# A change to a kernel

A Trainium2 kernel in Tile. Each change is traced through the code before it is run; then its result is given, and at the end why.

## The inputs

From the reference program:

~~~python
kernel_name = 'mk_conv_seq_d2_conv_nhwc512_17ea09'
~~~

The reference program's inputs, by name, type and shape:

~~~text
x: float32 [8, 32, 32, 512]
L0_conv_gn_scale: float32 [512]
L0_conv_gn_bias: float32 [512]
L0_conv_w_qkv: float32 [512, 1536]
L0_conv_b_qkv: float32 [1536]
L0_conv_w_out: float32 [512, 512]
L0_conv_b_out: float32 [512]
L1_conv_ln_g: float32 [512]
L1_conv_ln_b: float32 [512]
L1_conv_wq: float32 [512, 512]
L1_conv_bq: float32 [512]
L1_conv_wv: float32 [512, 512]
L1_conv_bv: float32 [512]
L1_conv_dw_w: float32 [512, 1, 7, 7]
L1_conv_dw_b: float32 [512]
L1_conv_pw_w: float32 [2, 512, 1, 1]
L1_conv_mq_w: float32 [512, 512]
L1_conv_mq_b: float32 [512]
L1_conv_mk_w: float32 [512, 512]
L1_conv_mk_b: float32 [512]
L1_conv_mv_w: float32 [512, 512]
L1_conv_mv_b: float32 [512]
L1_conv_mo_w: float32 [512, 512]
L1_conv_mo_b: float32 [512]
L1_conv_mlp_w: float32 [512, 512]
L1_conv_mlp_b: float32 [512]
~~~

## The kernel

This version passes the check below. Parts that the changes do not touch are left out, as marked.

~~~python
from contextlib import ExitStack
import concourse.bass as bass
import concourse.tile as tile
from concourse import mybir
from concourse.bass import ds, ts
from concourse.masks import make_identity
from concourse._compat import with_exitstack
F32 = mybir.dt.float32
I32 = mybir.dt.int32
AF = mybir.ActivationFunctionType
ALU = mybir.AluOpType
AX = mybir.AxisListType
PSUM = bass.MemoryType.PSUM
DRAM = bass.MemoryType.DRAM
P = 128
B = 8
H = W = 32
S = H * W
C = 512
NC = C // P
NT = S // P
QB = 512
NQB = S // QB
NQT = QB // P
NH = 8
HD = 64
NHP = NH // 2
GRP = 16
G = 16
NS = G * G
KS = 7
# ... lines 32 to 37 stand in the diff
    class Engine:
        def __init__(self, tc, engine):
            self.tc, self.engine = tc, engine
        def __getattr__(self, name):
            op = getattr(self.engine, name)
            def issue(*args, **kwargs):
# ... lines 44 to 51 left out
class Attention:
    def __init__(self, nc, ident, ps_mm, ps_sc, ps_av, work):
        self.nc, self.ident, self.work = nc, ident, work
        self.ps_mm, self.ps_sc, self.ps_av = ps_mm, ps_sc, ps_av
        self.av = self.sums = None
    def scores(self, u):
        nc, n = self.nc, u["tiles"]
        nk = 2 * QB // n
        if u["at"] == 0:
            self.sums = self.work.tile([P, NQT, 2], F32, tag="sums", name="sums", bufs=3)
        u["sums"] = self.sums
        sc = [self.ps_sc.tile([P, 2 * QB], F32, tag="sc", name="sc") for _ in range(2)]
        for i in range(n):
            for k0 in range(0, nk, QB):
                w = min(QB, nk)
                for h in range(2):
                    rows = ds(h * HD, HD)
                    nc.tensor.matmul(
                        sc[h][:, ds(i * nk + k0, w)],
                        lhsT=u["q"][rows, ts(i, P)],
                        rhs=u["k"][rows, ds(k0, w)],
# ... lines 73 to 75 left out
        nmax = [self.work.tile([P, NQT], F32, tag="nmax", name="nmax", bufs=6) for _ in range(2)]
# ... lines 77 to 91 left out
        nc, n = self.nc, u["tiles"]
# ... lines 93 to 104 left out
        nc, n = self.nc, u["tiles"]
# ... lines 106 to 126 left out
    def turn(self):
        nc = self.nc
        ps = self.ps_mm.tile([P, QB], F32, tag="mm", name="mm")
        for i in range(NQT):
            nc.tensor.transpose(ps[:, ts(i, P)], self.rep[:, ts(i, P)], self.ident)
        self.inv = self.work.tile([P, QB], F32, tag="inv", name="inv", bufs=1)
        nc.scalar.copy(self.inv, ps)
    def scale(self, out):
        self.nc.vector.tensor_tensor(out, self.av, self.inv, ALU.mult)
class MovedAttention(Attention):
# ... lines 137 to 139 left out
    def push(self, before, after, **u):
# ... lines 141 to 143 left out
        if n == 0:
            self.sq = self.work.tile([P, 2, NSQ, NT, 2, SQ], F32, tag="sq", name="sq")
# ... lines 146 to 153 left out
    def moved(self):
        et = self.work.tile([P, 2, NSQ, NT, 2, SQ], F32, tag="et", name="et")
        for s in range(NSQ):
            for r in range(NSQ):
                self.nc.sync.dma_start(
                    et[ds(s, SQ, NSQ), :, r].rearrange("p h j n q -> p h (j n q)"),
                    self.sq[ts(r, SQ), :, s].rearrange("p h j n q -> p h (j n q)"),
                )
        return et
    def part(self, et, v, half, first):
        if half == 0 and first:
            self.av = self.ps_av.tile([P, QB], F32, tag="av", name="av")
        av = self.av[:, ts(half, 2 * P)].rearrange("p (n r q) -> p r n q", n=2, q=SQ)
        for j in range(0 if first else NQT, NQT if first else NT):
# ... lines 168 to 174 stand in the diff
                )
@with_exitstack
def attention_then_deformable_attention(
    ctx: ExitStack,
    tc: tile.TileContext,
# ... lines 180 to 184 left out
    w_out: bass.AP,
# ... lines 186 to 188 left out
    wq: bass.AP,
    bq: bass.AP,
    wv: bass.AP,
    bv: bass.AP,
    dw_w: bass.AP,
# ... lines 194 to 206 left out
):
    nc = tc.nc
    x_tok = x.rearrange("b h w c -> b (h w) c")
    out_tok = out.rearrange("b h w c -> b (h w) c")
    const = ctx.enter_context(tc.tile_pool(name="const", bufs=1))
    dram = ctx.enter_context(tc.tile_pool(name="dram", bufs=1, space=DRAM))
    ps_mm = ctx.enter_context(tc.tile_pool(name="ps_mm", bufs=3, space=PSUM))
    ps_sc = ctx.enter_context(tc.tile_pool(name="ps_sc", bufs=2, space=PSUM))
# ... lines 215 to 220 left out
    hat_d = [dram.tile([P, NT, C], F32, tag=f"hat{b}", name=f"hat_d{b}") for b in range(B)]
    def mm_tile():
        return ps_mm.tile([P, QB], F32, tag="mm", name="mm")
    def by_chunk(w):
        return w.rearrange("(c p) o -> p c o", p=P)
    def load_w(pool, w, name):
        t = pool.tile([P, NC, w.shape[1]], F32, tag=name, name=name)
        nc.sync.dma_start(t, by_chunk(w))
        return t
# ... lines 230 to 238 left out
    def add_cols(dst, w, vec, on_scalar=False):
        n = dst.shape[1]
        ps = mm_tile()
        for o in range(n):
            for c in range(NC):
                nc.tensor.matmul(
                    ps[:, o : o + 1],
                    lhsT=w[:, c, ts(o, P)],
# ... lines 247 to 254 left out
        else:
            nc.vector.tensor_tensor(dst, ps[:, 0:n], dst, ALU.add)
    def add_row(pool, dst, w, vec):
        rep = pool.tile([P, NC, P], F32, tag="rep", name="rep_w", bufs=1)
        nc.vector.tensor_copy(rep, vec.unsqueeze(2).to_broadcast([P, NC, P]))
        ps = mm_tile()
        for c in range(NC):
            nc.tensor.matmul(
                ps, lhsT=rep[:, c, :], rhs=w[:, c, :], start=(c == 0), stop=(c == NC - 1)
            )
        nc.vector.tensor_tensor(dst, ps, dst, ALU.add)
    def rstd(dst, var, eps):
        nc.vector.tensor_scalar(dst, var, eps, None, ALU.add)
        nc.gpsimd.tensor_tensor(dst, dst, minus_half[:, 0 : dst.shape[1]], ALU.pow)
    def project(lhsT, rhs):
        ps = mm_tile()
        out = ps[:, 0 : rhs(0).shape[-1]]
        for c in range(NC):
            nc.tensor.matmul(out, lhsT=lhsT(c), rhs=rhs(c), start=(c == 0), stop=(c == NC - 1))
        return out
    due = []
    def at(place, step):
        due.append((place, len(due), step))
    def run_due(until):
        now = sorted(x for x in due if x[0] < until)
# ... lines 280 to 286 stand in the diff
            ps.rearrange("p (i j) -> p i j", j=W),
# ... lines 288 to 300 stand in the diff
        elif first:
            nc.vector.tensor_scalar(acc, src, tap, None, ALU.mult)
        else:
            nc.vector.scalar_tensor_tensor(acc, src, tap, acc, ALU.mult, ALU.add)
    with ExitStack() as l0:
# ... lines 306 to 323 stand in the diff
        bqkv = load_cols(wp, b_qkv, "bqkv")
# ... lines 325 to 331 stand in the diff
        gmat = wp.tile([P, P], F32, tag="gmat", name="gmat")
        nc.gpsimd.memset(gmat, 1.0 / GRP)
        g3 = gmat.rearrange("p (g c) -> p g c", c=GRP)
        ng = P // GRP
        nc.gpsimd.affine_select(
            out=g3, in_=g3, pattern=[[-GRP, ng], [0, GRP]], compare_op=ALU.is_ge,
            fill=0.0, base=0, channel_multiplier=1,
        )
        nc.gpsimd.affine_select(
            out=g3, in_=g3, pattern=[[GRP, ng], [0, GRP]], compare_op=ALU.is_ge,
            fill=0.0, base=GRP - 1, channel_multiplier=-1,
        )
        att = MovedAttention(nc, ident, ps_mm, ps_sc, ps_av, work)
        xTs, qkv = {}, {}
        def norm_steps(b, start, places):
            room = {}
            def turn(t):
                blk, i = divmod(t, NQT)
# ... lines 350 to 364 stand in the diff
                    nc.vector.bn_stats(
                        room["stats"][:, c, i, :], xTs[b, blk][:, c, ts(half, 2 * P)]
                    )
            def gather():
                mv = room["mv"] = work.tile([P, NC, 2], F32, tag="mv", name="mv")
                stats = room["stats"]
                for c in range(NC):
                    nc.vector.bn_aggr(mv[:, c, :], stats[:, c, :, :].rearrange("p s f -> p (s f)"))
            def means():
# ... lines 374 to 381 left out
                nc.vector.tensor_tensor(dev, dev, mv[:, :, 1], ALU.add)
            def deviations():
# ... lines 384 to 388 left out
                room["add"] = work.tile([P, NC], F32, tag="nadd", name="nadd")
                nc.vector.tensor_tensor(room["add"], room["mu"], room["rs"], ALU.mult)
                nc.vector.tensor_tensor(room["add"], gbi, room["add"], ALU.subtract)
            def norm(blk):
                xT, add, rs = xTs[b, blk], room["add"], room["rs"]
                for c in range(NC):
                    if b == 0:
                        nc.vector.tensor_scalar(
                            xT[:, c, :], xT[:, c, :], rs[:, c : c + 1], add[:, c : c + 1],
                            ALU.mult, ALU.add,
                        )
                    else:
                        nc.scalar.activation(
                            xT[:, c, :], xT[:, c, :], AF.Identity,
                            bias=add[:, c : c + 1], scale=rs[:, c : c + 1],
                        )
            steps = [
                *(lambda t=t: turn(t) for t in range(NT)),
                *(lambda i=i: two_tiles(i) for i in range(NT // 2)),
                gather, means, deviations,
                *(lambda blk=blk: norm(blk) for blk in range(NQB)),
            ]
            for place, what in zip(places, steps):
                at(start + place, what)
# ... lines 413 to 431 stand in the diff
                    for c in range(NC):
                        nc.tensor.matmul(
                            ps[:, ts(i, P)],
                            lhsT=xT[:, c, ts(i, P)],
# ... lines 436 to 442 stand in the diff
                for blk in range(NQB)
                for step in (
                    lambda blk=blk: rows("k", C + hp * P, kb, blk),
                    lambda blk=blk: rows("q", hp * P, qb, blk),
                    lambda blk=blk: values(blk * NQT),
                )
            ]
            for place, s in zip(places, steps):
                at(place, s)
# ... lines 452 to 480 stand in the diff
                nc.gpsimd.tensor_tensor(hat, hat, lng_row, ALU.mult)
                nc.gpsimd.tensor_tensor(hat, hat, lnb_row, ALU.add)
                to_hat.dma_start(hat_d[b][:, t, :], hat)
            for t in range(NT):
                for place, what in zip(places[t], (fetch, add, out, summed, norm)):
                    at(place, lambda t=t, what=what: what(t))
        def attention_out(attT, hp, qt, n, et, sums, room):
            blk, t = divmod(qt, NQT)
            half = t // 2
            at(n + 0.02, lambda: att.part(et, room["v"], half, True))
            at(n + 1.02, lambda: att.part(et, room["v"], half, False))
            if half == 0:
                return
            def scale():
                t = attT[hp, blk] = work.tile([P, QB], F32, tag="attT", name="attT", bufs=NQB * NHP)
                att.scale(t)
            at(n + 0.9, lambda: att.share(sums))
            at(n + 1.04, att.turn)
            at(n + 1.85, scale)
        def last_places(n, t):
            place = n + (1.1 if t < NQT else 4) + 0.05 * t
# ... lines 502 to 607 stand in the diff
                    if n % per == 0 and b > 0:
# ... lines 609 to 626 stand in the diff
                        attention_out(attT, hp, qt, n + 3, et, att.sums, t)
        out_steps(B - 1, attT, [last_places(B * per, t) for t in range(NT)], last=True)
        run_due(B * per + 100)
    with ExitStack() as l1:
        nc = tc.nc
        def pool(name, bufs=1):
            return l1.enter_context(tc.tile_pool(name=name, bufs=bufs, reuse_waits="tile"))
        cv, late, late2, first, cvhat, raw, wp = (
            pool(n) for n in ("cv", "late", "late2", "first", "cvhat", "raw", "w2")
        )
        work = pool("work1", 2)
        nc = InOrder(tc)
        wq_r = load_w(first, wq, "wq_r")
        wvk = wp.tile([P, NC, C], F32, tag="wvk", name="wvk")
        wvv = wp.tile([P, NC, C], F32, tag="wvv", name="wvv")
        wqq = wp.tile([P, NC, C], F32, tag="wqq", name="wqq")
        bqq, bvk, bvv, bv_c, bq_c, lng, lnb = (
            wp.tile([P, NC], F32, tag=n, name=n)
            for n in ("bqq", "bvk", "bvv", "bv_c", "bq_c", "lng", "lnb")
        )
        dwb = cv.tile([P, NC], F32, tag="dwb", name="dwb")
        dww = cv.tile([P, NC, KS * KS], F32, tag="dww", name="dww")
        pww = cv.tile([P, NC, 2], F32, tag="pww", name="pww")
        def load_small():
            with nc.allow_non_contiguous_dma(reason="small vectors onto partitions"):
                for t, v in (
                    (bvk, mk_b), (bv_c, bv), (bvv, mv_b), (bqq, mq_b), (bq_c, bq), (lng, ln_g),
# ... lines 654 to 656 left out
        def load_conv():
            with nc.allow_non_contiguous_dma(reason="small vectors onto partitions"):
                nc.sync.dma_start(dwb, dw_b.rearrange("(c p) -> p c", p=P))
                nc.sync.dma_start(dww, dw_w.rearrange("(c p) a u v -> p c (a u v)", p=P))
# ... lines 661 to 664 left out
        refs = cv.tile([P, 2, 2], F32, tag="refs", name="refs")
        pid = cv.tile([P, 1], I32, tag="pid", name="pid")
        rc = cv.tile([P, 2], I32, tag="rc", name="rc")
        nc.gpsimd.iota(pid, pattern=[[0, 1]], base=0, channel_multiplier=1)
        nc.vector.tensor_scalar(rc[:, 0:1], pid, 4, None, ALU.logical_shift_right)
        nc.vector.tensor_scalar(rc[:, 1:2], pid, G - 1, None, ALU.bitwise_and)
        for h in range(2):
            nc.vector.tensor_copy(refs[:, h, :], rc)
        nc.vector.tensor_scalar(refs[:, 1, 0:1], refs[:, 1, 0:1], float(P // G), None, ALU.add)
        nc.vector.tensor_scalar(refs, refs, 0.5, 2.0 / G, ALU.add, ALU.mult)
        nc.vector.tensor_scalar(refs, refs, -1.0, None, ALU.add)
        pads = [cv.tile([P, PADH, PADW], F32, tag=f"pad{i}", name=f"pad{i}") for i in range(PADS)]
        for pad in pads:
            nc.gpsimd.memset(pad, 0.0)
        att = Attention(nc, ident, ps_mm, ps_sc, ps_av, work)
        smps = {}
        def prep():
            wT = cvhat.tile([P, 2, NC, C], F32, tag="hat", name="wT")
            raws = {}
            def fetch(w, name):
                raws[name] = raw.tile([P, NC, C], F32, tag="hat", name="raw", bufs=2)
                nc.sync.dma_start(raws[name], by_chunk(w))
            def turn(w, k, m):
                ps = mm_tile()
                for c in range(NC):
                    nc.tensor.transpose(ps[:, ts(c, P)], w[:, c, ts(m, P)], ident)
                nc.scalar.copy(wT[:, k, m, :], ps)
            def product(dst, k, raw, i):
                ps = project(lambda m: wT[:, k, m, ts(i, P)], lambda m: raw[:, m, :])
                nc.scalar.copy(dst[:, i, :], ps)
            fetch(wv, "wv")
            fetch(mk_w, "mk")
# ... lines 697 to 701 left out
            fetch(mv_w, "mv")
            for name, k, dst, bias, b_in in (
                ("mk", 1, wvk, bvk, bv_c), ("mv", 1, wvv, bvv, bv_c), ("mq", 0, wqq, bqq, bq_c)
            ):
# ... lines 706 to 710 left out
                if name == "mk":
                    fetch(mq_w, "mq")
                if name == "mv":
                    load_late()
        chat, room = {}, {}
        def conv_fetch(b):
            chat[b] = cvhat.tile([P, NT, C], F32, tag="hat", name="hat")
# ... lines 718 to 723 stand in the diff
                lambda c: hat[:, par * NC + c, ts(cb, P)], lambda c: wq_r[:, c, :]
            )
        def fill_end(cb, par):
            conv_pad(pads[cb % PADS], room["ps"], bq_row, par)
# ... lines 728 to 734 stand in the diff
                nc.scalar.activation(o[:, cb, :], o[:, cb, :], AF.Gelu, bias=dwb[:, cb : cb + 1])
        def offsets(b):
            o = room[b, "o"]
            ps = mm_tile()
            for h in range(2):
                for cb in range(NC):
                    nc.tensor.matmul(
                        ps[:, ts(h, 2)], lhsT=o[:, cb, ts(h, P)], rhs=pww[:, cb, :],
                        start=(cb == 0), stop=(cb == NC - 1),
                    )
            room["th"] = cv.tile([P, 4], F32, tag="th", name="th")
# ... lines 746 to 748 left out
        def gather(b, h):
            for k in range(4):
                row = room["row", k] = cv.tile([P, C], F32, tag="row", name="row", bufs=4)
                nc.gpsimd.indirect_dma_start(
                    out=row,
# ... lines 754 to 757 left out
        def sample(b, h):
            if h == 0:
                smps[b] = cv.tile([P, 2, C], F32, tag="smp", name="smp")
            s = smps[b][:, h, :]
            for k in range(4):
                row, weight = room["row", k], room[b, "wt"][:, k, h : h + 1]
                if k == 0:
                    nc.vector.tensor_scalar(s, row, weight, None, ALU.mult)
# ... lines 766 to 773 stand in the diff
            for h in range(2):
                gather(b, h)
                sample(b, h)
        def corners(th):
            vt = nc.vector
            def small(name, dt=F32):
                return cv.tile([P, 4], dt, tag=name, name=name)
            co = small("co")
            vt.tensor_tensor(co, th, refs.rearrange("p h o -> p (h o)"), ALU.add)
            vt.tensor_scalar(co, co, 1.0, G / 2.0, ALU.add, ALU.mult)
            vt.tensor_scalar(co, co, 1.0, 0.5 * (W - 1), ALU.add, ALU.mult)
# ... lines 785 to 790 left out
            c2 = cv.tile([P, 2, 4], F32, tag="c2", name="c2")
            vt.tensor_tensor(c2[:, 0, :], cf, up, ALU.subtract)
            vt.tensor_scalar(c2[:, 1, :], c2[:, 0, :], 1.0, None, ALU.add)
            w2 = cv.tile([P, 2, 4], F32, tag="w2", name="w2")
            vt.tensor_tensor(w2[:, 1, :], co, c2[:, 0, :], ALU.subtract)
            vt.tensor_scalar(w2[:, 0, :], w2[:, 1, :], -1.0, 1.0, ALU.mult, ALU.add)
            cl = cv.tile([P, 2, 4], F32, tag="cl", name="cl")
            vt.tensor_scalar(cl, c2, 0.0, float(W - 1), ALU.max, ALU.min)
            inside = cv.tile([P, 2, 4], F32, tag="inside", name="inside")
            vt.tensor_tensor(inside, cl, c2, ALU.is_equal)
            vt.tensor_tensor(w2, w2, inside, ALU.mult)
            cl4 = cl.rearrange("p a (h o) -> p a h o", o=2)
            w4 = w2.rearrange("p a (h o) -> p a h o", o=2)
            wt = cv.tile([P, 4, 2], F32, tag="wt", name="wt")
            fi = cv.tile([P, 4, 2], F32, tag="fi", name="fi")
            for k in range(4):
                ax, ay = k % 2, k // 2
                vt.tensor_tensor(wt[:, k, :], w4[:, ax, :, 1], w4[:, ay, :, 0], ALU.mult)
                vt.scalar_tensor_tensor(
                    fi[:, k, :], cl4[:, ay, :, 0], float(W), cl4[:, ax, :, 1], ALU.mult, ALU.add
                )
            ii = cv.tile([P, 4, 2], I32, tag="ii", name="ii")
            vt.tensor_copy(ii, fi)
            return ii, wt
        hat, keys, vals, queries, attH = {}, {}, {}, {}, {}
        def fetch_hat(hi):
            hat[hi] = raw.tile([P, NC, C], F32, tag="hat", name="hat_h", bufs=2)
# ... lines 818 to 836 left out
        def back_steps(hi, start, step, tail=False):
            b, half = divmod(hi, 2)
            xs = mid[b].rearrange("(t p e) c -> e t p c", e=2, p=P)[half]
            outs = out_tok[b].rearrange("(t p e) c -> e t p c", e=2, p=P)[half]
            xr, z, zn, zT, res = {}, {}, {}, {}, {}
            def fetch(t):
                xr[t] = tmp("xr", 4)
                nc.sync.dma_start(xr[t], xs[t])
            def add(t):
                nc.gpsimd.tensor_tensor(xr[t], xr[t], bo_row, ALU.add)
            def joined(t):
                ps = project(lambda c: attH[hi][:, c, ts(t, P)], lambda c: wo[:, c, :])
                z[t] = tmp("z", 5)
                nc.vector.tensor_tensor(z[t], ps, xr[t], ALU.add)
                stats = work.tile([P, 6], F32, tag="stats", name="stats")
                mv = xr["mv", t] = work.tile([P, 3], F32, tag="mv", name="mv")
                nc.vector.bn_stats(stats, z[t])
                nc.vector.bn_aggr(mv[:, 0:2], stats)
                rstd(mv[:, 2:3], mv[:, 1:2], 1e-5)
# ... lines 856 to 866 left out
            def mlp(t):
                res["ps", t] = project(lambda c: zT[t][:, ts(c, P)], lambda c: wm[:, c, :])
            def biased(t):
                res[t] = tmp("res", 3)
                nc.vector.tensor_tensor(res[t], res["ps", t], bm_row, ALU.add)
            def gelu(t):
                nc.scalar.activation(res[t], res[t], AF.Gelu)
            def end(t):
                nc.gpsimd.tensor_tensor(res[t], res[t], z[t], ALU.add)
                nc.gpsimd.dma_start(outs[t], res[t])
            for t in range(NC):
                n, pair = start + step * t, start + step * (t - t % 2)
                places = (pair - 0.7 * step, pair + 0.05), (n + 0.46, n + 0.51), (n + 0.65, n + 0.72, n + 0.95)
                if tail:
                    places = (n - 0.7, n - 0.6), (n, n + 0.01), (n + 0.11, n + 0.12, n + 0.125)
                steps = (fetch, add), (joined, norm), (turned, mlp, biased)
                for place, what in zip(sum(places, ()), sum(steps, ())):
                    at(place, lambda t=t, what=what: what(t))
                if t % 2 == 1:
                    for what, after in ((gelu, 0.96), (end, 0.97)):
                        for i in (t - 1, t):
                            at(n + (0.13 if tail else after), lambda i=i, what=what: what(i))
        def unit_steps(n):
            hi, hp = divmod(n, NHP)
            b = hi // 2
            u = dict(tiles=NQT, at=0, v=lambda j, h: vals[b][:, j, ds((2 * hp + h) * HD, HD)])
            def scores():
                u["q"], u["k"] = queries.pop((hi, hp)), keys[b][:, hp, :]
                u["e"] = att.scores(u)
            def scale():
                if hp == 0:
                    attH[hi] = work.tile([P, NHP, QB], F32, tag="attH", name="attH")
                att.scale(attH[hi][:, hp, :])
            at(n, scores)
            at(n + 0.54, lambda: att.share(u["sums"]))
            at(n + 0.56, lambda: att.transposed(u, 0))
            at(n + 0.68, lambda: att.transposed(u, 1))
            at(n + 0.9, att.turn)
            at(n + 1.09, lambda: att.product(u))
            at(n + 1.1, scale)
# ... lines 907 to 917 stand in the diff
                for j in range(count):
                    x = j / count
                    x = 0.26 + 0.2 * x / 0.45 if x < 0.45 else 0.57 + 0.36 * (x - 0.45) / 0.55
                    places.append(n + x)
            taps = KS * KS
            return [places[i : i + taps] for i in range(0, len(places), taps)]
# ... lines 924 to 931 stand in the diff
                slots = slots[-2:] if len(slots) > 1 else [slots[0], slots[0] + 0.26]
                filled = slots[1]
                for par, place in enumerate(slots):
                    at(place, lambda b=b, cb=cb, par=par: fill(b, cb, par))
# ... lines 936 to 944 stand in the diff
            for h, (p0, p1) in enumerate(((0.8, 1.3), (1.31, 1.7))):
                at(last + p0, lambda h=h: gather(b, h))
                at(last + p1, lambda h=h: sample(b, h))
            first = 2 * NHP * b
            for hp, place in enumerate((-1.82, -1.81, 1.18, 2.18)):
                at(max(first + place, last + 2.18), lambda hp=hp: key_step(b, hp))
            for t, place in enumerate((-0.82, 0.18)):
                at(first + place, lambda t=t: value_step(b, t))
        def load_late():
            nonlocal bq_row, wo, wm, bo_row, bm_row
            bq_row = load_row(wp, bq, "bq_row")
            wo = load_w(late2, mo_w, "wo")
            wm = load_w(late2, mlp_w, "wm")
            bo_row = load_row(late, mo_b, "bo_row")
            bm_row = load_row(late2, mlp_b, "bm_row")
            load_conv()
        def rows():
            add_row(work, bo_row, wo, bvv)
            add_row(work, bm_row, wm, lnb)
        def scaled():
            for c in range(NC):
                nc.vector.tensor_scalar(wm[:, c, :], wm[:, c, :], lng[:, c : c + 1], None, ALU.mult)
# ... lines 967 to 973 stand in the diff
        for t in range(2):
            value_step(0, t)
        query_step(0, 0)
        at(0.2, rows)
        at(0.21, scaled)
# ... lines 979 to 984 stand in the diff
            if hi + 1 < 2 * B:
                back_steps(hi, NHP * (hi + 1), 1)
            else:
                back_steps(hi, NHP * (hi + 1) + 0.2, 0.1, tail=True)
        run_due(float("inf"))
# ... lines 990 to 996 left out
_OUTS = [((B, H, W, C), "float32")]
def kernel(**inputs):
# ... lines 999 to 1005 left out
    for name in _INS:
        a = _np.ascontiguousarray(inputs[name])
        arrays[f"in_{name}_dram"] = a
        args.append(nc.dram_tensor(f"in_{name}_dram", a.shape, _mybir.dt.from_np(a.dtype), kind="ExternalInput").ap())
    for i, (shape, dtype) in enumerate(_OUTS):
        dt = _mybir.dt.from_np(_np.dtype(dtype))
        args.append(nc.dram_tensor(f"out_{i}_dram", shape, dt, kind="ExternalOutput").ap())
# ... lines 1013 to 1016 left out
~~~

## The check

Each version is built for the chip and then run in the instruction-level simulator with its race detector on. The run must end, and the outputs must be finite and agree with the reference within bounds. A version can fail by a data race, a semaphore race, a deadlock, NaN or inf, wrong values, a read of memory that it has not written, or a refusal by the build. The simulator fills memory that was never written with NaN and refuses most reads of bytes that still belong to an earlier tile. Tile gives a tile its slot at its first write; tiles of one tag take their slots in the order in which the code first writes them, while other ready work may be reordered; a deadlock over slots is found when the kernel is built. The race detector takes semaphore waits and drains, with what follows from them, as order. Queue order serves between TensorE's matmuls and transposes, except in the row-tile case below; on another engine it does not order a compute instruction's write after an earlier compute instruction's read, whatever the distance. It also counts as data races, when nothing orders them, two engines on one PSUM bank and 32-partition quadrant, reads included; two matmuls from different row tiles of one tiling mode into one bank and quadrant; and two Pool instructions in which different Q7 cores both read or both write the same 16 partitions, the cores being counted from each operand's start partition. A wait on an engine's compute instruction covers its earlier compute instructions. Most reads of SBUF or PSUM bytes last written under another tensor's name are refused, padding included.

## Change 1, to the kernel above

~~~diff
--- before.py
+++ after.py
@@ -32,6 +32,7 @@
 SQ = 32
 NSQ = P // SQ
 PADS = 2
+EARLY = 6
 PADW = W + 6
 PADH = H + 5
 class InOrder:
@@ -168,7 +169,7 @@
             for h in range(2):
                 self.nc.tensor.matmul(
                     av[ds(h * HD, HD)],
-                    lhsT=v[:, j, ds(h * HD, HD)],
+                    lhsT=v[not first][:, j % NQT, ds(h * HD, HD)],
                     rhs=et[:, h, :, j],
                     start=(j == 0),
                     stop=(j == NT - 1),
@@ -280,7 +281,7 @@
         due[:] = [x for x in due if x[0] >= until]
         for x in now:
             x[2]()
-    o_first = dram.tile([P, NC, NS], F32, tag="o_first", name="o_first")
+    o_early = [dram.tile([P, NC, NS], F32, tag=f"o{b}", name=f"o_early{b}") for b in range(EARLY)]
     def conv_pad(pad, ps, bq_row, half):
         nc.vector.tensor_tensor(
             pad[:, ds(3 + half * (H // 2), H // 2), ds(3, W)],
@@ -288,13 +289,13 @@
             bq_row.rearrange("p (i j) -> p i j", j=W),
             ALU.add,
         )
-    def conv_tap(acc, pad, dww, cb, u, v, part=None):
-        tap = dww[:, cb, u * KS + v : u * KS + v + 1]
+    def conv_tap(acc, pad, dww, cb, i, first, part=None):
+        u, v = divmod(i, KS)
+        tap = dww[:, cb, i : i + 1]
         src = pad[:, ds(u, G, 2), ds(v, G, 2)]
         acc = acc.rearrange("p (i j) -> p i j", j=G)
-        first = u == 0 and v == 0
         if part is not None:
-            to = acc if first else part().rearrange("p (i j) -> p i j", j=G)
+            to = acc if first else part.rearrange("p (i j) -> p i j", j=G)
             nc.scalar.activation(to, src, AF.Copy, scale=tap)
             if not first:
                 nc.gpsimd.tensor_tensor(acc, to, acc, ALU.add)
@@ -306,18 +307,19 @@
         wp = l0.enter_context(tc.tile_pool(name="w0", bufs=1))
         work = l0.enter_context(tc.tile_pool(name="work0", bufs=2))
         nc = InOrder(tc)
-        NX = 4
+        NX = 2
         NX_T = 3
         xs = {}
         def load_x(b, t):
-            if b < B and (b, t) not in xs:
+            if b < B:
                 xs[b, t] = work.tile([P, C], F32, tag="x", name="x", bufs=NX)
                 nc.gpsimd.dma_start(xs[b, t], x_tok[b][ts(t, P), :])
         x2 = work.tile([P, NC, QB], F32, tag="xT", name="x2", bufs=NX_T)
-        for t in range(NX):
-            load_x(0, t)
-            xs[0, NX + t] = x2[:, t, :]
-            nc.sync.dma_start(xs[0, NX + t], x_tok[0][ts(NX + t, P), :])
+        for t in range(NQT):
+            xs[0, t] = work.tile([P, C], F32, tag="attT", name="x0", bufs=NQB * NHP)
+            nc.gpsimd.dma_start(xs[0, t], x_tok[0][ts(t, P), :])
+            xs[0, NQT + t] = x2[:, t, :]
+            nc.sync.dma_start(xs[0, NQT + t], x_tok[0][ts(NQT + t, P), :])
         wqkv = wp.tile([P, NC, 3 * C], F32, tag="wqkv", name="wqkv")
         gsc = load_cols(wp, gn_scale, "gsc")
         gbi = load_cols(wp, gn_bias, "gbi")
@@ -325,7 +327,11 @@
         for i in (1, 0, 2):
             nc.sync.dma_start(wqkv[:, :, ts(i, C)], by_chunk(w_qkv)[:, :, ts(i, C)])
         bout = load_row(wp, b_out, "bout")
-        wout = load_w(wp, w_out, "wout")
+        room_w = {}
+        def load_weight(w):
+            room_w["w"] = work.tile([P, NC, C], F32, tag="w", name="w", bufs=1)
+            nc.gpsimd.dma_start(room_w["w"], by_chunk(w))
+        load_weight(w_out)
         lng_row = load_row(wp, ln_g, "lng_row")
         lnb_row = load_row(wp, ln_b, "lnb_row")
         nc.vector.tensor_scalar(bqkv[:, 0:NC], bqkv[:, 0:NC], 1.0 / HD, None, ALU.mult)
@@ -350,15 +356,15 @@
                 if i == 0:
                     xTs[b, blk] = work.tile([P, NC, QB], F32, tag="xT", name="xT", bufs=NX_T)
                 if t == 0:
-                    room["stats"] = work.tile([P, NC, NT // 2, 6], F32, tag="stats", name="stats")
+                    room["stats"] = work.tile([P, NC, NT // 2, 6], F32, tag="stats", name="stats", bufs=1)
                 ps = mm_tile()
                 for c in range(NC):
                     nc.tensor.transpose(ps[:, ts(c, P)], xs[b, t][:, ts(c, P)], ident)
                 nc.scalar.copy(xTs[b, blk][:, :, ts(i, P)], ps.rearrange("p (c q) -> p c q", q=P))
-                if b > 0 or t < NX:
+                if b > 0:
                     load_x(b + (t + NX) // NT, (t + NX) % NT)
-                    if b == 0:
-                        load_x(1, t)
+                elif t < NX:
+                    load_x(1, t)
             def two_tiles(i):
                 blk, half = divmod(i, NQT // 2)
                 for c in range(NC):
@@ -413,19 +419,20 @@
         def qkv_steps(b, hp, places):
             room = qkv[b, hp] = {}
             def rows(name, w0, bias, blk):
-                if blk == 0:
+                if name == "q":
+                    out = room[name, blk] = work.tile([P, QB], F32, tag=name, name=name, bufs=3)
+                elif blk == 0:
                     room[name] = work.tile([P, S], F32, tag=name, name=name)
                 xT = xTs[b, blk]
                 ps = project(lambda c: wqkv[:, c, ds(w0, P)], lambda c: xT[:, c, :])
-                out = room[name][:, ts(blk, QB)]
                 if name == "k":
                     out = room[name].rearrange("p (s j q) -> p s j q", s=NSQ, q=SQ)
                     out, ps = out[:, :, ts(blk, NQT), :], att.by_blocks(ps)
                 scale = 1.0 if name == "k" else 1.0 / HD
                 nc.scalar.activation(out, ps, AF.Identity, bias=bias, scale=scale)
             def values(t0):
-                if t0 == 0:
-                    room["v"] = work.tile([P, NT, P], F32, tag="v", name="v")
+                v = work.tile([P, NQT, P], F32, tag="v", name="v", bufs=3)
+                room.setdefault("v", []).append(v)
                 xT = xTs[b, t0 // NQT]
                 ps = mm_tile()
                 for i in range(4):
@@ -436,7 +443,7 @@
                             rhs=wqkv[:, c, ds(2 * C + hp * P, P)],
                             start=(c == 0), stop=(c == NC - 1),
                         )
-                nc.scalar.copy(room["v"][:, t0 : t0 + 4, :], ps.rearrange("p (t o) -> p t o", o=P))
+                nc.scalar.copy(v, ps.rearrange("p (t o) -> p t o", o=P))
             kb, qb = bqkv[:, NC + hp : NC + hp + 1], bqkv[:, hp : hp + 1]
             steps = [
                 step
@@ -452,29 +459,36 @@
         def out_steps(b, attT, places, last=False):
             src = x_tok[b].rearrange("(t p) c -> p t c", p=P)
             dst = mid[b].rearrange("(t p) c -> p t c", p=P)
-            room = {}
+            room, rows = {}, {}
             to_mid, to_hat = (nc.scalar, nc.gpsimd) if last else (nc.sync, nc.sync)
+            def row(name, t):
+                k = (t if name == "xr" else NT + t) // NQT
+                if not last or k >= NX_T:
+                    return work.tile([P, C], F32, tag="xr", name=name, bufs=5)
+                if k not in rows:
+                    rows[k] = work.tile([P, NC, QB], F32, tag="xT", name="rows", bufs=NX_T)
+                return rows[k][:, t % NQT, :]
             def fetch(t):
-                room[t] = work.tile([P, C], F32, tag="xr", name="xr", bufs=6)
+                room[t] = row("xr", t)
                 nc.gpsimd.dma_start(room[t], src[:, t, :])
             def add(t):
                 nc.gpsimd.tensor_tensor(room[t], room[t], bout, ALU.add)
             def out(t):
                 room["ps", t] = project(
-                    lambda c: attT[c, t // NQT][:, ts(t % NQT, P)], lambda c: wout[:, c, :]
+                    lambda c: attT[c, t // NQT][:, ts(t % NQT, P)], lambda c: room_w["w"][:, c, :]
                 )
             def summed(t):
                 xr = room[t]
                 nc.vector.tensor_tensor(xr, room["ps", t], xr, ALU.add)
                 to_mid.dma_start(dst[:, t, :], xr)
-                stats = work.tile([P, 6], F32, tag="stats", name="stats1", bufs=2)
+                stats = work.tile([P, 6], F32, tag="stats1", name="stats1", bufs=2)
                 mv = room["mv", t] = work.tile([P, 3], F32, tag="mv1", name="mv1", bufs=3)
                 nc.vector.bn_stats(stats, xr)
                 nc.vector.bn_aggr(mv[:, 0:2], stats)
                 rstd(mv[:, 2:3], mv[:, 1:2], 1e-5)
             def norm(t):
                 xr, mv = room[t], room["mv", t]
-                hat = work.tile([P, C], F32, tag="hat", name="hat", bufs=3)
+                hat = row("hat", t)
                 nc.vector.tensor_scalar(
                     hat, xr, mv[:, 0:1], mv[:, 2:3], ALU.subtract, ALU.mult
                 )
@@ -502,106 +516,111 @@
             ready = n - 3.5 + 0.1 * t if t < 6 else place - 0.2
             added = ready + 1.3 if t < 6 else place - 0.07
             return ready, added, place, place + 0.001, place + 0.0775
-        def first_conv(n):
-            room = {"pad": {}, "o": {}}
-            def fetch():
-                room["w"] = [work.tile([P, C], F32, tag="x", name="wq_x", bufs=NX) for _ in range(NC)]
-                for c in range(NC):
-                    nc.gpsimd.dma_start(room["w"][c], by_chunk(wq)[:, c, :])
-                rest = work.tile([P, NC, QB], F32, tag="xT", name="rest_x", bufs=NX_T)
-                rest = rest.rearrange("p c q -> p (c q)")
-                room["bq"] = rest[:, 0:C]
-                nc.gpsimd.dma_start(room["bq"], bq.partition_broadcast(P))
-                room["dww"] = wp.tile([P, NC, KS * KS], F32, tag="dww_x", name="dww_x")
-                nc.gpsimd.dma_start(room["dww"], dw_w.rearrange("(c p) a u v -> p c (a u v)", p=P))
-                pad = rest[:, ds(C, PADH * PADW)]
-                nc.gpsimd.memset(pad, 0.0)
-                pad = pad.rearrange("p (i j) -> p i j", j=PADW)
-                part = work.tile([P, C], F32, tag="hat", name="part_x", bufs=3)
-                o = work.tile([P, C], F32, tag="hat", name="o_x", bufs=3)
-                room["part"] = part
-                for cb in range(2):
-                    room["pad"][cb], room["o"][cb] = pad, o[:, ts(cb, NS)]
-            def fetch2():
-                pads = wp.tile([P, NC, 3 * C], F32, tag="wqkv", name="pads_x")
-                o = pads[:, 2, :]
-                for i in range(2):
-                    pad = pads[:, i, 0 : PADH * PADW]
-                    nc.gpsimd.memset(pad, 0.0)
-                    room["pad"][2 + i] = pad.rearrange("p (i j) -> p i j", j=PADW)
-                    room["o"][2 + i] = o[:, ts(i, NS)]
-            def operand(cb):
-                room["hat", cb] = [
-                    work.tile([P, C], F32, tag="xr", name="hat_x", bufs=6) for _ in range(2)
-                ]
-                for par in range(2):
-                    nc.sync.dma_start(
-                        room["hat", cb][par].rearrange("p (t c) -> p t c", c=P),
-                        hat_d[0][:, ts(par, NC), ts(cb, P)],
-                    )
-            def fill(cb, par):
-                hat = room["hat", cb][par]
-                ps = project(lambda c: hat[:, ts(c, P)], lambda c: room["w"][c])
-                room["ps", cb, par] = ps
-            def fill_end(cb, par):
-                conv_pad(room["pad"][cb], room["ps", cb, par], room["bq"], par)
-            def tap(cb, i, part):
+        conv = {}
+        def conv_prep():
+            conv["bq"] = wp.tile([P, C], F32, tag="bq_x", name="bq_x")
+            nc.gpsimd.dma_start(conv["bq"], bq.partition_broadcast(P))
+            conv["dww"] = wp.tile([P, NC, KS * KS], F32, tag="dww_x", name="dww_x")
+            nc.gpsimd.dma_start(conv["dww"], dw_w.rearrange("(c p) a u v -> p c (a u v)", p=P))
+            conv["pad"] = wp.tile([P, PADH, PADW], F32, tag="pad_x", name="pad_x")
+            nc.gpsimd.memset(conv["pad"], 0.0)
+            conv["part"] = wp.tile([P, 2, NS], F32, tag="part_x", name="part_x")
+        def conv_chunk(b, cb, n):
+            room = {}
+            def operand():
+                room["hat"] = work.tile([P, NT, P], F32, tag="hat_x", name="hat_x", bufs=1)
+                nc.sync.dma_start(room["hat"], hat_d[b][:, :, ts(cb, P)])
+            def fill(par):
+                room["ps", par] = project(
+                    lambda c: room["hat"][:, par * NC + c, :], lambda c: room_w["w"][:, c, :]
+                )
+            def fill_end(par):
+                conv_pad(conv["pad"], room["ps", par], conv["bq"], par)
+            def tap(i, name, part):
+                first = name not in room
+                if first:
+                    room[name] = work.tile([P, NS], F32, tag=name, name=name, bufs=2 if part else 1)
                 conv_tap(
-                    room["o"][cb], room["pad"][cb], room["dww"], cb, i // KS, i % KS,
-                    (lambda: room["part"][:, ts(i % 2, NS)]) if part else None,
-                )
-            def store(cb):
-                nc.gpsimd.dma_start(o_first[:, cb, :], room["o"][cb])
-            at(n + 10.5, fetch)
-            at(n + 24, fetch2)
-            taps = KS * KS
-            for cb, start in enumerate((12.2, 22.5, 25.2, 27.2)):
-                at(n + start - 1.6, lambda cb=cb: operand(cb))
-                for par in range(2):
-                    at(n + start + par, lambda cb=cb, par=par: fill(cb, par))
-                    at(n + start + par + 0.65, lambda cb=cb, par=par: fill_end(cb, par))
-                if cb < 2:
-                    for i in range(taps):
-                        at(n + start + 1.7 + 0.18 * i, lambda cb=cb, i=i: tap(cb, i, True))
-                    at(n + start + 10.7, lambda cb=cb: store(cb))
-            for j in range(2 * taps):
-                cb, i = divmod(j, taps)
-                if j < 10:
-                    place = n + 27.9 + 0.4 * j
-                elif j < 26:
-                    place = last_places(n + per, (j - 10) // 2)[2] + 0.02
-                else:
-                    place = n + per + 12
-                at(place, lambda cb=cb + 2, i=i: tap(cb, i, False))
-            at(n + per + 13, lambda: store(2))
-            at(n + per + 13, lambda: store(3))
+                    room[name], conv["pad"], conv["dww"], cb, i, first,
+                    conv["part"][:, i % 2, :] if part else None,
+                )
+            def joined():
+                nc.gpsimd.tensor_tensor(room["oa"], room["od"], room["oa"], ALU.add)
+                nc.gpsimd.dma_start(o_early[b][:, cb, :], room["oa"])
+            starts, counts, end = conv_plan[cb]
+            at(n + starts[0] - 2.5, operand)
+            for par, place in enumerate(starts):
+                at(n + place, lambda par=par: fill(par))
+                at(n + int(place) + 0.85 + 0.03 * par, lambda par=par: fill_end(par))
+            i = 0
+            for unit, by_scalar, by_vector in counts:
+                early = by_scalar // 2
+                for k in range(by_scalar):
+                    place = 0.05 + 0.01 * k if k < early else 0.9 + 0.01 * k
+                    at(n + unit + place, lambda i=i: tap(i, "oa", True))
+                    i += 1
+                for k in range(by_vector):
+                    place = 0.86 + 0.01 * k if unit != end else 0.1 + 0.01 * k
+                    at(n + unit + place, lambda i=i: tap(i, "od", False))
+                    i += 1
+            assert i == KS * KS
+            at(n + end + 0.84, joined)
+        conv_plan = [
+            ((24.3, 25.3),
+             ((26, 3, 2), (27, 4, 2), (28, 6, 3), (29, 6, 3), (30, 6, 2), (31, 6, 2), (32, 3, 1)), 32),
+            ((32.3, 32.6),
+             ((33, 6, 2), (34, 6, 2), (35, 4, 0), (36, 6, 3), (37, 4, 0), (38, 5, 0), (39, 4, 0),
+              (40, 5, 2)), 41),
+            ((41.3, 41.6),
+             ((42, 6, 3), (43, 5, 1), (44, 6, 3), (45, 5, 1), (46, 5, 1), (47, 4, 0), (48, 6, 3)), 49),
+            ((49.3, 49.6),
+             ((50, 6, 2), (51, 6, 3), (52, 6, 3), (53, 5, 2), (54, 4, 1), (55, 4, 1), (56, 4, 2)), 56),
+        ]
         per = NHP * NT
+        first_places = [
+            (-1, -1, 1.3, -1, 0.3, 2.3),
+            (2.3, 5.3, 9.3, 3.3, 10.3, 12.3),
+            (13.3, 15.3, 16.3, 14.3, 17.3, 18.3),
+            (19.3, 20.3, 21.3, 22.3, 24.3, 26.3),
+        ]
         pair_places = [
-            (-5.7, -3.7, -1.7, -4.7, -2.7, -0.7),
-            (2.3, 5.3, 9.3, 3.3, 10.6, 12.3),
-            (13.3, 15.3, 16.3, 14.3, 17.3, 18.3),
-            (19.3, 20.3, 21.3, 22.3, 24.3, 25.3),
+            (-5.7, -2.7, -1.7, -3.7, -0.7, 2.3),
+            (4.3, 1.3, 10.3, 6.6, 9.2, 11.6),
+            (12.3, 14.6, 17.2, 13.6, 18.3, 19.3),
+            (20.3, 20.6, 21.3, 22.3, 23.3, 27.3),
         ]
-        last_pair = (19.3, 20.3, 21.3, 22.3, 23.3, 23.6)
         norm_places = [
-            *(18.6, 19.6, 20.6, 21.6, 22.4, 22.5, 23.3, 23.4),
-            *(20.85, 21.86, 22.86, 23.95),
+            *(4.4, 8.4, 12.4, 16.4, 21.4, 22.4, 22.5, 23.4),
+            *(9.85, 17.86, 22.86, 23.95),
             *(24.9, 24.96, 25.25, 25.85, 26.85),
         ]
-        out_places = [0.3, 1.3, 4.3, 6.3, 7.3, 8.3, 10.3, 11.3]
+        out_places = [3.3, 5.3, 6.3, 7.3, 11.3, 13.3, 14.3, 15.3]
         norm_steps(0, -100, norm_places)
-        at(5.4, lambda: add_row(work, bout, wout, bqkv[:, 2 * NC : 3 * NC]))
-        qkv_steps(0, 0, (-1, -1, 1.3, -1, 0.3, 2.3))
+        at(5.4, lambda: add_row(work, bout, room_w["w"], bqkv[:, 2 * NC : 3 * NC]))
+        qkv_steps(0, 0, first_places[0])
+        at(3.5, conv_prep)
         run_due(0)
         attT = {}
         for b in range(B):
             first = b * per
             for hp in range(1, NHP):
-                places = pair_places[hp] if b + 1 < B or hp + 1 < NHP else last_pair
-                qkv_steps(b, hp, [first + p for p in places])
+                places = first_places if b == 0 else pair_places
+                qkv_steps(b, hp, [first + p for p in places[hp]])
             if b + 1 < B:
                 norm_steps(b + 1, first, norm_places)
                 qkv_steps(b + 1, 0, [first + per + p for p in pair_places[0]])
+            if b > 0:
+                chunks = [(b - 2, cb) for cb in range(1, NC)] + [(b - 1, 0)]
+                if b == 1:
+                    at(first + 15.6, lambda: load_weight(wq))
+                else:
+                    for place, w in ((0.95, w_out), (7.6, wq), (9.95, w_out), (15.6, wq)):
+                        at(first + place, lambda w=w: load_weight(w))
+                for i, cb in chunks:
+                    if 0 <= i < EARLY:
+                        conv_chunk(i, cb, first - per if cb else first)
+                if b + 1 == B:
+                    at(first + 17.9, lambda: load_weight(w_out))
             for hp in range(NHP):
                 for qt in range(NT):
                     n = first + hp * NT + qt
@@ -609,18 +628,16 @@
                         last, attT = attT, {}
                         out_steps(
                             b - 1, last,
-                            [[n + p - 2.5, n + p - 1.4, n + p, int(n + p) + 0.85, n + p + 1.55]
+                            [[n + p - 2.4, n + p - 1.4, n + p, int(n + p) + 0.85, n + p + 1.55]
                              for p in out_places],
                         )
-                    if n == B * per - per:
-                        first_conv(n)
                     t = qkv[b, hp]
                     et = att.push(
                         before=lambda n=n: run_due(n + 0.8),
                         after=lambda n=n: run_due(n + 1),
                         tiles=1,
                         at=qt % NQT,
-                        q=t["q"][:, ts(qt, P)],
+                        q=t["q", qt // NQT][:, ts(qt % NQT, P)],
                         k=t["k"],
                     )
                     if et is not None:
@@ -718,6 +735,9 @@
             nc.sync.dma_start(chat[b], hat_d[b][:, :, :])
         def conv_out(b):
             room[b, "o"] = cv.tile([P, NC, NS], F32, tag="o", name="o", bufs=2)
+        def conv_load(b):
+            conv_out(b)
+            nc.sync.dma_start(room[b, "o"], o_early[b][:, :, :])
         def fill(b, cb, par):
             hat = chat[b]
             room["ps"] = project(
@@ -728,7 +748,7 @@
         def tap(b, cb, i):
             if (cb, i) == (0, 0):
                 conv_out(b)
-            conv_tap(room[b, "o"][:, cb, :], pads[cb % PADS], dww, cb, i // KS, i % KS)
+            conv_tap(room[b, "o"][:, cb, :], pads[cb % PADS], dww, cb, i, i == 0)
         def conv_gelu(b):
             o = room[b, "o"]
             for cb in range(NC):
@@ -766,8 +786,7 @@
                 else:
                     nc.vector.scalar_tensor_tensor(s, row, weight, s, ALU.mult, ALU.add)
         def points(b):
-            conv_out(b)
-            nc.sync.dma_start(room[b, "o"], o_first[:, :, :])
+            conv_load(b)
             conv_gelu(b)
             offsets(b)
             targets(b)
@@ -907,11 +926,7 @@
             if n + 1 < 2 * B * NHP:
                 at(n + 0.17, lambda: query_step(*divmod(n + 1, NHP)))
         def conv_counts():
-            units = [40, 40, 39, 39, 38]
-            units += [19, 26, 27, 27, 32, 32, 33]
-            for _ in range(3, B):
-                units += [25, 13, 25, 31, 26, 28, 23, 25]
-            return units
+            return [0, 0] + [8] * ((B - EARLY) * NC * KS * KS // 8)
         def conv_places():
             places = []
             for n, count in enumerate(conv_counts()):
@@ -924,8 +939,8 @@
         def conv_steps():
             chunks, filled = conv_places(), -2
             for k, places in enumerate(chunks):
-                b, cb = 1 + k // NC, k % NC
-                if cb == 0 and b > 1:
+                b, cb = EARLY + k // NC, k % NC
+                if cb == 0:
                     at(max(int(places[0]) - 2.45, filled + 0.02), lambda b=b: conv_fetch(b))
                 free = max(filled, chunks[k - PADS][-1] if k >= PADS else filled)
                 slots = [n + 0.49 for n in range(-1, 60) if free < n + 0.49 < places[0] - 0.05]
@@ -936,9 +951,10 @@
                     at(place + 0.04, lambda cb=cb, par=par: fill_end(cb, par))
                 for i, place in enumerate(places):
                     at(place, lambda b=b, cb=cb, i=i: tap(b, cb, i))
-                if cb == NC - 1:
-                    point_steps(b, int(places[-1]) + 1)
-        def point_steps(b, last):
+        def point_steps(b):
+            last = 2 * NHP * b - NHP
+            if b < EARLY:
+                at(last - 1.5, lambda: conv_load(b))
             at(last - 0.035, lambda: conv_gelu(b))
             at(last + 0.535, lambda: offsets(b))
             at(last + 0.75, lambda: targets(b))
@@ -967,7 +983,6 @@
         bq_row = wo = wm = bo_row = bm_row = None
         prep()
         fetch_hat(0)
-        conv_fetch(1)
         fetch_hat(1)
         for hp in range(NHP):
             key_step(0, hp)
@@ -979,6 +994,8 @@
         for n in range(2 * B * NHP):
             unit_steps(n)
         conv_steps()
+        for b in range(1, B):
+            point_steps(b)
         for hi in range(2 * B):
             if hi > 1:
                 at(NHP * (hi - 1) - 1, lambda hi=hi: fetch_hat(hi))
~~~

### Trace

1. Hunks in order.
   - `EARLY = 6` is new.
   - `part` takes `v[not first][:, j % NQT, ...]`.
   - `o_early` is six DRAM tiles replacing `o_first`.
   - `conv_tap` takes a flat tap index and a `first` flag.
   - `NX` becomes 2, and `x0` borrows tag `attT` (8 slots).
   - `wout` becomes tag `w`, bufs=1, reloaded through `load_weight`. Norm `stats` gets bufs=1.
   - `q` and `v` become half tiles, bufs=3.
   - `out_steps` takes rows from `xr` (bufs=5), or from `xT` for most rows of the last batch.
   - `first_conv` becomes `conv_prep`, `conv_chunk` and `conv_plan` (tags `hat_x`, `oa`, `od`, `pad_x`, `part_x`). The place tables change.
   - Phase two adds `conv_load`, new `conv_counts`, `conv_steps` from batch 6, and `point_steps(b)` at a fixed place. `conv_fetch(1)` goes.

2. Weight tile `w`. With `per = 32`, batch 1 uses the initial `w_out` for outs at 3.3 to 15.3, loads `wq` at 15.6 and fills at 24.3 and 25.3. In batch 2, chunk 1 fills at 0.3 and 0.6 with `wq`, and `w_out` loads at 0.95 for outs 3.3 to 7.3. Then `wq` at 7.6 serves fills 9.3 and 9.6, `w_out` at 9.95 serves outs 11.3 to 15.3, and `wq` at 15.6 serves 17.3 and 17.6. Batch 7 reloads `w_out` at 17.9, after its last fill. Every reader gets the right weight.

3. Tag `q`, three slots. In a later batch q(1,0) is written at 1.3 and q(1,1) at 9.2; q(0,0) ends with unit 3. q(2,0) at 14.6 takes the slot of q(0,1), and q(2,1) at 18.3 that of q(1,0), whose last unit is 11. q(3,1) at 23.3 takes q(2,0), last unit 19. Each tile exists before its unit, for example q(3,1) before 28.

4. Tag `v`, three slots. Reads come at `n + 3.02` and `n + 4.02` of the groups. Assuming one group per two units (the push lines are left out), v(1,1) at 11.6 follows the last v(0,0) read at 10.02, v(2,1) at 19.3 follows 18.02, and v(3,1) at 27.3 follows 26.02. `j % NQT` with `v[not first]` selects the right half.

5. Tag `xT`, three slots. `turn(4)` of the next batch at 21.4 needs xTs[b,0], last read at 21.3 (`values(0)` of pair 3). `turn(0)` at 36.4 needs xTs[b,1], last read at 27.3. The last batch's `rows` tiles start after unit 31, since its `out_steps` is called after the loop. No cycle arises.

6. Conv plan totals. Chunk 0 gives 5+6+9+9+8+8+4 = 49, chunk 1 8+8+4+9+4+5+4+7 = 49, chunk 2 9+6+9+6+6+4+9 = 49, chunk 3 8+9+9+7+5+5+6 = 49. The assertion holds.

7. Does every tap precede `joined` at `n + end + 0.84`? Chunk 0 has `end` 32 and the entry `(32, 3, 1)`. `early = 3 // 2 = 1`, so the scalar taps fall at 32.05, 32.91 and 32.92. The vector tap has `0.1 ... if unit == end` and is in time; the scalar ones have no such case. `joined` adds and stores `oa` at 32.84, so two taps are absent from `o_early[b][:, 0, :]`. Chunk 3 with `(56, 4, 2)` puts taps at 56.92 and 56.93 after 56.84, also two lost. These late taps still write a live `oa` tile, so no refusal follows; the stored values are finite and short of two products. How far this moves the output cannot be bounded exactly: `corners` scales coordinates so that most points fall outside, which damps it.

8. Phase two, tag `o`: `cv.tile([P, NC, NS], F32, tag="o", name="o", bufs=2)`. How many batches hold an `o` tile at once? `conv_counts()` is `[0, 0] + [8] * 49`, since 2·4·49/8 = 49. Batch 6's tap (0, 0) is therefore in unit 2 at 2.26, and calls `conv_out(6)`. Its 196 taps end in unit 26. Batch 7's first tap is number 196: 196/8 = 24.5, unit 26, j = 4, place about 26.60, and its taps end in unit 50.

9. Readers: `point_steps(b)` sets `last = 2 * NHP * b - NHP = 8b - 4`. Batch 6 has `last` 44, with `conv_gelu` at 43.965 and `offsets` at 44.535. Batch 7 has `last` 52. So o(6) lives from 2.26 to 44.535 and o(7) from 26.60 to 52.535.

10. Early batches: `conv_load(b)` runs at `last - 1.5` and is last read at `last + 0.535`. That gives o(1) 2.5 to 4.535, o(2) 10.5 to 12.535, o(3) 18.5 to 20.535, o(4) 26.5 to 28.535, o(5) 34.5 to 36.535. Up to o(3) these share the slot that o(6) does not hold, and fit.

11. At 26.5 o(4) takes the second slot. At 26.60 the first tap of o(7) wants a slot while o(6) and o(4) hold both. o(4) is freed only by `offsets(4)` at 28.535, behind later Vector taps and attention work. The `InOrder` body is left out, so this point alone could depend on the scheduler.

12. o(5) does not depend on that. The tag's first writes in code order are o(0), o(6), o(1), o(2), o(3), o(4), o(7), o(5). The load of o(5) follows o(7), with o(6) and o(7) both held. o(6) is freed only when the `offsets(6)` matmuls have read it, and those write an `mm` tile from `mm_tile()`. Tiles of tag `mm` are first written in code order, so `offsets(5)`, at 36.535, must write its own first. `offsets(5)` reads o(5), which waits for the slot of o(6) or o(7). o(7) is later still, at 52.535. The cycle is o(5) load → slot of o(6) → `offsets(6)` → `mm` order → `offsets(5)` → o(5) load. No reordering of other work breaks it.

13. Could the slot of o(6) be freed otherwise? `conv_gelu` works in place on `room[b, "o"]`, and `offsets` reads that same tile; no copy to another tag or to DRAM is made for batches 6 and 7. The answer is no.

14. Remaining places. `pads` alternate by `cb % PADS`, with filling held until `chunks[k - PADS][-1]`. `chat` for batches 6 and 7 is fetched in `conv_steps`, so dropping `conv_fetch(1)` leaves no reader unserved. `o_early[0]` is fully stored before `points(0)` reads it, apart from the taps of step 7.

15. Weighing: two faults stand. The lost taps of step 7 would appear only on comparison after a run, and may be damped. Three live tiles over two slots of tag `o` are met while the kernel is built and hold on every schedule. The forecast is a slot deadlock found by the build.

Verdict before the run: it deadlocks (chance of passing: 4 in 100).

### Result

The version deadlocked.

~~~text
DeadlockException: Deadlock detected!
Tile xr_20654 (needed by I-20655, InstDMACopy from kernel.py::45) is waiting for a slot of tag 'xr' (without tag= or offset=, a tile's tag is its name) of pool 'work1' (bufs=4); all of that tag's slots are held by xr_20089, xr_20346, xr_20348, xr_20652.
Tile o_20266 (needed by I-20267, InstTensorScalarPtr from kernel.py::45) is waiting for a slot of tag 'o' (without tag= or offset=, a tile's tag is its name) of pool 'cv' (bufs=2); all of that tag's slots are held by o_17004, o_20244.
If the tiles on a line above must be live at the same time, raise bufs= for their tag or give some of them another tag.
  line 1030, in kernel: with _tile.TileContext(nc) as tc:
~~~

## Trying a fix

Steps 8 to 11 found it: o_20266 is the first tap of batch 7 (unit 26) on tag 'o' of 'cv', bufs=2, whose holders o_17004 and o_20244 fit o(6) and o(4). The 'xr' line of 'work1' is likely a consequence. A repair can end o(6) early; step 7's late taps need mending too.

~~~diff
--- before.py
+++ after.py
@@ -282,5 +282,5 @@
         for x in now:
             x[2]()
-    o_early = [dram.tile([P, NC, NS], F32, tag=f"o{b}", name=f"o_early{b}") for b in range(EARLY)]
+    o_early = [dram.tile([P, NC, NS], F32, tag=f"o{b}", name=f"o_early{b}") for b in range(B)]
     def conv_pad(pad, ps, bq_row, half):
         nc.vector.tensor_tensor(
@@ -557,5 +557,5 @@
                 early = by_scalar // 2
                 for k in range(by_scalar):
-                    place = 0.05 + 0.01 * k if k < early else 0.9 + 0.01 * k
+                    place = 0.05 + 0.01 * k if k < early or unit == end else 0.9 + 0.01 * k
                     at(n + unit + place, lambda i=i: tap(i, "oa", True))
                     i += 1
@@ -952,8 +952,9 @@
                 for i, place in enumerate(places):
                     at(place, lambda b=b, cb=cb, i=i: tap(b, cb, i))
+                if cb == NC - 1:
+                    at(places[-1], lambda b=b: nc.sync.dma_start(o_early[b][:, :, :], room[b, "o"]))
         def point_steps(b):
             last = 2 * NHP * b - NHP
-            if b < EARLY:
-                at(last - 1.5, lambda: conv_load(b))
+            at(last - 1, lambda: conv_load(b))
             at(last - 0.035, lambda: conv_gelu(b))
             at(last + 0.535, lambda: offsets(b))
~~~

Batches 6 and 7 now leave through DRAM after their last taps, about 26.5 and 50.85, and return at 43 and 51, so at most two 'o' tiles are live at once in code, with no SBUF added. The scalar taps of units 32 and 56 now precede `joined` and the next `fill_end`. The risks are a DRAM order slip at 50.85 against 51, and faults in left-out lines that the deadlock hid. Chance of passing: 80 in 100.

The patched version passed the check.

The run confirms that the 'o' shortage is gone and the outputs agree; the patched version was not run on a chip. The patch cures the slot fault, keeping two slots. "About 26.5" should be about 26.43. It gives up keeping late results in SBUF, at the cost of a store and a reload. The load of o(4) moves to 27. The tap hunk was not tested alone. Another place is `bufs=3` in `conv_out`, space permitting.

## Why change 1 failed

Tag `o` had two slots, and a third tile cannot be first written until a holder's last reader is done; the check's text gives first writes in code order and the message gives the shortage. The original also had `bufs=2`, but `point_steps` followed each batch's last tap at `int(places[-1]) + 1`, so tiles were released in the order taken.

On a chip. The build stops while the instructions are being ordered, so no program exists and nothing reaches a chip.

The trace in hindsight. Steps 8 to 11 hold and decided it. The message names this stall: the waiting instruction is a Vector one, only batches 6 and 7 first write an `o` tile by a tap, and only batch 7's comes while two others are held. Step 11 left open whether the stall closes. That it closed at this point, before `offsets(4)` could release o(4), rests on scheduling in the left-out `InOrder` body. Step 12's o(5) cycle rests on the same shortage but lies later and was not reached.

Step 7's lost taps recount correctly, but their effect was not run: the deadlock came first, and the patched version places them before `joined`. Step 4 assumed the grouping in the left-out push lines.

To carry over. When work for late batches is moved ahead of its consumer while other batches' short loads share its tag, list each tile's first write and last read by place and count those live at each new first write against `bufs`. A count above `bufs` means that the write waits; it deadlocks when the release of every holder depends on work that must come after that write.
